# A change to a kernel

A Trainium2 kernel in raw Bass. Each change is traced through the code before it is run; then its result is given, and at the end why.

## The inputs

The reference program's inputs, by name, type and shape:

~~~text
L0_attn_x: float32 [2, 1024, 512]
L0_attn_Wq: float32 [512, 512]
L0_attn_bq: float32 [512]
L0_attn_Wk: float32 [512, 512]
L0_attn_bk: float32 [512]
L0_attn_Wv: float32 [512, 512]
L0_attn_bv: float32 [512]
L0_attn_Wo: float32 [512, 512]
L0_attn_bo: float32 [512]
L0_ffn_gate_w: float32 [1792, 512]
L0_ffn_gate_su: float32 [1792, 4]
L0_ffn_gate_sv: float32 [4, 512]
L0_ffn_up_w: float32 [1792, 512]
L0_ffn_up_su: float32 [1792, 4]
L0_ffn_up_sv: float32 [4, 512]
L0_ffn_down_w: float32 [512, 1792]
L0_ffn_down_su: float32 [512, 4]
L0_ffn_down_sv: float32 [4, 1792]
L1_attn_in_proj_w: float32 [10304, 512]
L1_attn_conv_weight: float32 [6144, 4]
L1_attn_conv_bias: float32 [6144]
L1_attn_dt_bias: float32 [64]
L1_attn_A_log: float32 [64]
L1_attn_D: float32 [64]
L1_attn_norm_weight: float32 [4096]
L1_attn_out_proj_w: float32 [512, 4096]
L1_ffn_w_gate_up: float32 [2752, 512]
L1_ffn_w_down: float32 [512, 1376]
~~~

## The kernel

This version passes the check below. Parts that the changes do not touch are left out, as marked.

~~~python
from contextlib import ExitStack
import concourse.bass as bass
from concourse import mybir
ALU = mybir.AluOpType
ACT = mybir.ActivationFunctionType
AX = mybir.AxisListType
F32 = mybir.dt.float32
F32R = mybir.dt.float32r
BF16 = mybir.dt.bfloat16
B, L, D = 2, 1024, 512
P = 128
TT = L // P
KT = D // P
HALF = 512
EPS = 1e-5
NEG = -1e30
AH, HD = 32, 16
QUAD = 4
NQ = AH // QUAD
# ... lines 20 to 26 left out
MH, MP, MN, MG, MK = 64, 64, 128, 8, 4
HPG = MH // MG
GI = HPG * MP
XT = GI // P
CT = XT + 2
UNITS = 2 * MG
CPH = HALF // P
PROJ_AT = [(0, 1), (2,), (3, 4), (5,)]
SPLIT_AT = {1: (0, 1), 2: (2,), 3: (3, 4), 4: (5,)}
W_PER_G = CT + KT + XT
PROJ_PER_B = 2 * CT * MG
XN_AT = 33752
START = 1
ATT, PROJ, FFN0, STEPS_DT, MAMBA, FFN1, PHASES = range(7)
POST, PRE = range(2)
def build(nc, x, w_attn, qk_bias, bv, bo, w_ffn0, lr0, lr0_const, w_ffn1,
          w_mamba, w_dt, conv_par, dt_bias, a_log, d_skip, out):
    ctx = ExitStack()
    with ctx:
        def sb(name, shape, dt=F32, stack=ctx):
            return stack.enter_context(nc.sbuf_tensor(name, shape, dt))
        def sem(name):
            return ctx.enter_context(nc.semaphore(name))
        banks = ctx.enter_context(nc.psum_tensor("banks", [P, 8, HALF], F32))
        bank = [banks[:, i, :] for i in range(8)]
        X = sb("X", [P, TT, D])
        Y = sb("Y", [P, TT, D])
        xhi = sb("xhi", [P, KT, L], F32R)
        xlo = sb("xlo", [P, KT, L], F32R)
        ones = sb("ones", [P, P])
        ident = sb("ident", [P, P])
        upto = sb("upto", [P, P])
        after = sb("after", [P, P])
# ... lines 60 to 122 left out
        with ExitStack() as s:
            EC, WE, ED, DTH, AHI, ALO = range(6)
            tab = sb("tab", [P, 6, TT, MH], stack=s)
            d_half = sb("d_half", [P, MH], stack=s)
            with ExitStack() as s2:
                m_raw = sb("m_raw", [P, 2, D], stack=s2)
                wx_hi = sb("wx_hi", [P, CT, D], F32R, stack=s2)
                wx_lo = sb("wx_lo", [P, CT, D], F32R, stack=s2)
                wg_hi = sb("wg_hi", [P, KT, D], F32R, stack=s2)
                wg_lo = sb("wg_lo", [P, KT, D], F32R, stack=s2)
                wy_hi = sb("wy_hi", [P, XT, D], F32R, stack=s2)
                wy_lo = sb("wy_lo", [P, XT, D], F32R, stack=s2)
                cpar = sb("cpar", [P, CT * (MK + 1) + XT], stack=s2)
                gt = sb("gt", [P, 6, TT, HPG], stack=s2)
                gd = sb("gd", [P, 2, HPG], stack=s2)
                xbc = [sb(f"xbc{i}", [P, CT, HALF], stack=s2) for i in range(2)]
# ... lines 139 to 154 left out
                x_tm = sb("x_tm", [P, GI], stack=s2)
# ... lines 156 to 158 left out
                decay = sb("decay", [P, HPG, P], stack=s2)
                xdt = sb("xdt", [P, GI], stack=s2)
                xw = sb("xw", [P, GI], stack=s2)
                xd = sb("xd", [P, GI], stack=s2)
                state = sb("state", [P, GI], stack=s2)
                g_th = sb("g_th", [P, GI], stack=s2)
                yv = sb("yv", [P, GI], stack=s2)
                ss = sb("ss", [P, 1], stack=s2)
                rg = sb("rg", [P, 1], stack=s2)
                yn = sb("yn", [P, GI], stack=s2)
                yt_hi = sb("yt_hi", [P, XT, P], F32R, stack=s2)
                yt_lo = sb("yt_lo", [P, XT, P], F32R, stack=s2)
        consts_ready = sem("consts_ready")
        phase_end = sem("phase_end")
        held_waits = sem("held_waits")
        x_in = [sem("x_in0"), sem("x_in1")]
        x_kept = [sem("x_kept0"), sem("x_kept1")]
        out_done = [sem("out_done0"), sem("out_done1")]
        var_ready, rstd_ready = [sem("post_var"), sem("pre_var")], [sem("post_rstd"), sem("pre_rstd")]
        y_normed, x_added = sem("y_normed"), sem("x_added")
        xn_ready, xt_done, xt_hi, xt_free = (sem(n) for n in ("xn_ready", "xt_done", "xt_hi", "xt_free"))
        wv_in, wv_ready, v_used = sem("wv_in"), sem("wv_ready"), sem("v_used")
        wo_in, wo_ready, at_done, at_hi, at_free, o_done, o_free = (
            sem(n) for n in ("wo_in", "wo_ready", "at_done", "at_hi", "at_free", "o_done", "o_free"))
        wqk_in, wqk_ready, wqk_used = sem("wqk_in"), sem("wqk_ready"), sem("wqk_used")
        ring_done, ring_free = sem("ring_done"), sem("ring_free")
        part_hi_ready, part_lo_ready = sem("part_hi_ready"), sem("part_lo_ready")
        stacked = [[sem(f"stacked{par}_{h}") for h in range(QUAD)] for par in range(2)]
        ones_rows = sem("ones_rows")
        mx_ready, mask_built = sem("mx_ready"), sem("mask_built")
        mt_ready, mt_in = sem("mt_ready"), sem("mt_in")
        st_done = [sem("st_done0"), sem("st_done1")]
        exp_done = [sem("exp_done0"), sem("exp_done1")]
        masked = [sem("masked0"), sem("masked1")]
        pv_done, ot_ready, o_zero = sem("pv_done"), sem("ot_ready"), sem("o_zero")
        F = [{n: sem(f"{n}_{i}") for n in (
# ... lines 195 to 197 left out
        dt_turned_mm, dt_turned_ready = sem("dt_turned_mm"), sem("dt_turned_ready")
        dt_w_in, dt_w_ready, dt_mm, dt_sum, dt_soft, dt_a, dt_cs, dt_exp = (
            sem(n) for n in ("dt_w_in", "dt_w_ready", "dt_mm", "dt_sum", "dt_soft", "dt_a", "dt_cs", "dt_exp"))
        m_raw_in = [sem("m_raw_in0"), sem("m_raw_in1")]
        m_hi, m_split, cpar_in = sem("m_hi"), sem("m_split"), sem("cpar_in")
        gt_ready, m_zero = sem("gt_ready"), sem("m_zero")
        proj_done, gate_done = sem("proj_done"), sem("gate_done")
        pre_ready, conv_ready, cth_ready, xbc_ready = (
            sem(n) for n in ("pre_ready", "conv_ready", "cth_ready", "xbc_ready"))
        gate_th, gate_used = sem("gate_th"), sem("gate_used")
# ... lines 208 to 214 stand in the diff
        yt_done, yt_hi_ready, yt_ready, mo_done, mo_used = (
            sem(n) for n in ("yt_done", "yt_hi_ready", "yt_ready", "mo_done", "mo_used"))
        st_mm, state_ready, state_dec = sem("st_mm"), sem("state_ready"), sem("state_dec")
        started = [*out_done, x_added, phase_end, *exp_done, ot_ready, mt_in, gate_used, gate_done, yn_ready, yt_ready, x_tm_ready,
                   bc_ready, d_done, decay_ready, pool_x, inter_done, inter_used, intra_done, y_ready, ss_ready,
                   mo_done, mo_used, st_mm]
        block = ctx.enter_context(nc.Block())
        def held(eng, semaphore, value):
            eng.wait_ge(semaphore, value)
            eng.sem_inc(held_waits, 1)
        def leave(eng, b, phase):
            eng.drain().then_inc(phase_end, 1)
# ... lines 227 to 229 left out
        PIECES = [(h, i, s, min((i + 1) * P - s * HALF, HALF), s == i // CPH)
                  for h in range(QUAD) for i in range(TT) for s in range(i // CPH + 1)]
        NS, NP = len(STEPS), len(PIECES)
        def blocks(n):
            s, keys = STEPS[n]
            at, out = 0, []
            for j in keys:
                lo = max(j * P - s * HALF, 0)
                out.append((j, lo, at, HALF - lo))
# ... lines 239 to 246 left out
        def attention_order():
# ... lines 248 to 280 left out
            for t in range(NQ):
                for n in range(NS):
                    for q in range(QUAD):
                        yield "score", t, n, q
                        turning = n == NS - 2 and q < 2 and t + 1 < NQ
# ... lines 286 to 304 left out
        RING_ENDS = [o[:3] for o in ORDER if o[0] in ("piece", "values_in", "maxima", "turn") or o[0] == "proj" and o[3]]
        RING = len(RING_ENDS)
# ... lines 307 to 343 left out
        def m_uses(last):
            uses = []
# ... lines 346 to 479 left out
        def _(pe):
            pe.wait_ge(consts_ready, 1)
            def three(dst, a_hi, a_lo, w_hi, w_lo, kt, first, last):
                pe.matmul(dst, a_hi(kt), w_hi(kt), start=first, stop=False)
                pe.matmul(dst, a_lo(kt), w_hi(kt), start=False, stop=False)
                return pe.matmul(dst, a_hi(kt), w_lo(kt), start=False, stop=last)
            def tokens(dst, i, w_hi, w_lo, cols=None):
                tok = slice(i * P, (i + 1) * P)
                for kt in range(KT):
                    r = three(dst, lambda k: xhi[:, k, tok], lambda k: xlo[:, k, tok],
                              lambda k: w_hi[:, k, :], lambda k: w_lo[:, k, :], kt, kt == 0, kt == KT - 1)
                return r
            def features(dst, w_hi, w_lo, s):
                tok = slice(s * HALF, (s + 1) * HALF)
                for kt in range(KT):
                    r = three(dst, lambda k: w_hi[:, k * P:(k + 1) * P], lambda k: w_lo[:, k * P:(k + 1) * P],
                              lambda k: xhi[:, k, tok], lambda k: xlo[:, k, tok], kt, kt == 0, kt == KT - 1)
                return r
# ... lines 498 to 509 left out
            def factor(b, n, p, par, m, first=False):
# ... lines 511 to 514 left out
                dst = bank[4 + (3 * par + m) % 2]
                if not (first and m < 2):
                    pe.wait_ge(f["weff"], (b * n + t) * 3 + m - 1)
                if m < 2:
                    for k in range(KT):
                        r = pe.matmul(dst[:, k * P:(k + 1) * P],
                                      f_lrc[:, m * D + k * P:m * D + (k + 1) * P],
                                      f_lr[par][:, m * P:(m + 1) * P], start=True, stop=True,
                                      skip_group_check=True)
# ... lines 524 to 527 left out
            def ffn(b, i, n, lowrank):
# ... lines 529 to 541 left out
                def down(t, par, i, middle=False):
# ... lines 543 to 547 left out
                    for i in (i, i + 1):
# ... lines 549 to 551 left out
                        tok = slice(i * P, (i + 1) * P)
# ... lines 553 to 632 left out
            with pe.Fori(0, B) as b:
# ... lines 634 to 640 left out
                for what, *arg in ORDER:
                    use = (what, *arg[:2])
                    if what == "proj":
                        f, use_f, part = arg
                        which, tok = use_f // 2, slice(use_f % 2 * HALF, (use_f % 2 + 1) * HALF)
# ... lines 646 to 724 left out
                for i in range(TT + 1):
# ... lines 726 to 732 left out
                    if i > 0:
# ... lines 734 to 738 left out
                        tokens(bank[(i - 1) % 2][:], i - 1, wo_hi, wo_lo).then_inc(o_done, 1)
# ... lines 740 to 749 left out
                def steps_in(s):
                    tok = slice(s * HALF, (s + 1) * HALF)
                    for kt in range(KT):
                        r = three(bank[6 + s][0:MH, :], lambda k: wdt_hi[:, k, :], lambda k: wdt_lo[:, k, :],
                                  lambda k: xhi[:, k, tok], lambda k: xlo[:, k, tok], kt, kt == 0, kt == KT - 1)
                    r.then_inc(dt_turned_mm, 1)
                def steps_turn(s):
                    held(pe, dt_turned_ready, b * 2 + s + 1)
                    for i in half(s):
                        pe.transpose(bank[3][:, i * MH:(i + 1) * MH], dt_turned[:, i * P:(i + 1) * P],
                                     ident[0:MH, 0:MH]).then_inc(dt_mm, 1)
# ... lines 761 to 765 left out
                def project(g, s, ft):
                    pe.wait_ge(m_split, b * (MG * W_PER_G) + g * W_PER_G + (ft + 1))
                    features(bank[ft % 2][:], wx_hi[:, ft, :], wx_lo[:, ft, :], s).then_inc(proj_done, 1)
                def bank_read(g, at, uses):
                    if at < 2:
                        pe.wait_ge(conv_ready, b * PROJ_PER_B + CT + g * (2 * CT))
                        pe.wait_ge(gate_used, START + (b * MG + g) * TT)
                        return
                    kind, n = uses[at - 2]
                    if kind == "proj":
# ... lines 776 to 792 stand in the diff
                    for q in range(2):
                        h4 = slice(q * HPG // 2, (q + 1) * HPG // 2)
                        dst = bank[4 + q][:].rearrange("p (h l) -> p h l", l=P)
                        pe.matmul(dst, after_r[:], au_hi[:, h4, :], start=True, stop=False)
                        r = pe.matmul(dst, after_r[:], au_lo[:, h4, :], start=False, stop=True)
                    r.then_inc(d_done, 1)
                def m_group(g, first, last):
                    uses = m_uses(last)
                    at = 0
                    for c in range(TT):
                        it = (b * MG + g) * TT + c
                        s, ck = c // CPH, slice(c % CPH * P, (c % CPH + 1) * P)
# ... lines 805 to 815 stand in the diff
                        pe.matmul(bank[3][:, P:2 * P], xbc[s][:, XT, ck], xbc[s][:, XT + 1, ck],
# ... lines 817 to 866 stand in the diff
                normed(b * 4 + 2, 0)
                pe.wait_ge(dt_w_ready, b + 1)
                steps_in(0)
                for ft in range(CT):
                    if ft == 1:
                        steps_turn(0)
                    if ft >= 2:
                        pe.wait_ge(conv_ready, b * PROJ_PER_B + ft - 1)
                    project(0, 0, ft)
                    if ft == 2:
# ... lines 877 to 879 left out
                    if ft == 3:
                        steps_turn(1)
                    if ft == 4:
                        decay_sums()
                        leave(pe, b, STEPS_DT)
                pe.wait_ge(dt_exp, b * 3 + 3)
                enter(pe, b, MAMBA)
                m_group(0, True, False)
                with pe.Fori(1, MG - 1) as g:
                    m_group(g, False, False)
# ... lines 890 to 898 stand in the diff
                leave(pe, b, FFN1)
        @block.scalar
        def _(act):
            act.wait_ge(consts_ready, 1)
            def turned(src):
                return src.rearrange("p (k t) -> p k t", t=P)
            def normed_y(e, tiles):
                for i in tiles:
                    if i % CPH == 0:
                        act.wait_ge(rstd_ready[POST], e * 2 + i // CPH + 1)
                    act.activation(Y[:, i, :], Y[:, i, :], ACT.Identity, scale=rstd[:, POST, i:i + 1],
                                   bias=shift[:, POST, i:i + 1]).then_inc(y_normed, 1)
            def normed_x(e, e_in_row, tiles):
                src = x_next if e_in_row == 0 else X
                last = tiles[0]
                for i in (*tiles, None):
                    if i is not None:
                        dst = xn_of(e_in_row, i // CPH)
# ... lines 917 to 920 left out
                        act.activation(dst[:, i % 2, :], src[:, i, :], ACT.Identity, scale=rstd[:, PRE, i:i + 1],
                                       bias=shift[:, PRE, i:i + 1]).then_inc(xn_ready, 1)
                    if i != tiles[0]:
                        act.wait_ge(xt_done, e * TT + last + 1)
                        act.copy(xhi[:, :, last * P:(last + 1) * P], turned(bank[4 + last % 2])).then_inc(xt_hi, 1)
                    last = i
            def ffn(b, i, n):
# ... lines 928 to 932 left out
                def hidden_hi(t, par, s, middle=False):
# ... lines 934 to 937 left out
                    act.copy(h_hi[par][:, s * HALF:(s + 1) * HALF], hf[:, s, :]).then_inc(f["hi_done"], 1)
# ... lines 939 to 978 left out
            with act.Fori(0, B) as b:
                enter(act, b, ATT)
                for what, *arg in ORDER:
# ... lines 982 to 996 left out
                    elif what == "score" and arg[2] % 2:
# ... lines 998 to 1003 left out
                        act.activation(probs[n % 2][:, 2 * p:2 * p + 2, 0:w], banks[:, 2 * p:2 * p + 2, 0:w],
                                       ACT.Exp, scale=1.0 / HD ** 0.5).then_inc(exp_done[p], 1)
                leave(act, b, ATT)
                enter(act, b, PROJ)
                for i in range(TT):
                    act.wait_ge(at_done, b * TT + i + 1)
                    act.copy(xhi[:, :, i * P:(i + 1) * P], turned(bank[2 + i % 2])).then_inc(at_hi, 1)
# ... lines 1011 to 1017 left out
                def split_hi(dst, n, g):
                    act.wait_ge(m_raw_in[n % 2], (b * (MG * W_PER_G // 2) + g * (W_PER_G // 2) + n // 2) * 16 + 16)
                    raw = m_raw[:, n % 2, :]
                    if n >= CT + KT:
                        col = CT * (MK + 1) + (n - CT - KT)
                        act.activation(raw, raw, ACT.Copy, scale=cpar[:, col:col + 1])
                        act.drain()
                    act.copy(dst, raw).then_inc(m_hi, 1)
                def before_conv(src, pi, n, s, first=False):
                    ft, par = n % CT, n % 2
                    act.wait_ge(proj_done, pi + 1)
# ... lines 1029 to 1035 left out
                def conv_tanh(pi, n, s):
                    act.wait_ge(conv_ready, pi + 1)
                    act.activation(xbc[s][:, n % CT, :], conv[n % 2][:], ACT.Tanh, scale=0.5).then_inc(cth_ready, 1)
                def turned_hi(it):
                    act.wait_ge(yt_done, it + 1)
                    act.wait_ge(mo_done, START + it)
                    act.copy(yt_hi[:], turned(bank[2])).then_inc(yt_hi_ready, 1)
                def decay_exp(it):
                    act.wait_ge(d_done, START + it + 1)
                    act.wait_ge(intra_done, START + it)
                    act.activation(decay[:].rearrange("p (a h) l -> p a (h l)", a=2), banks[:, 4:6, :], ACT.Exp
                                   ).then_inc(decay_ready, 1)
                def m_group(g, first, last):
                    uses = m_uses(last)
# ... lines 1050 to 1058 left out
                    for c in range(TT):
                        it = (b * MG + g) * TT + c
                        start = first and c == 0
                        act.wait_ge(xtr_done, it + 1)
                        act.wait_ge(pool_x, START + it)
                        act.copy(x_tm[:], bank[2]).then_inc(x_tm_ready, 1)
# ... lines 1065 to 1070 left out
                        while uses[at][0] == "proj":
                            n = uses[at][1]
# ... lines 1073 to 1078 left out
                                turned_yet = True
                                more_splits(c)
                            if n % CT:
                                conv_tanh(p0 + (n - 1), n - 1, s1)
                            if n % CT == CT - 1:
                                conv_tanh(p0 + n, n, s1)
                            at += 1
                        if start:
                            decay_exp(it)
# ... lines 1088 to 1103 stand in the diff
                            act.wait_ge(mo_done, START + it)
                            for k in range(2):
                                split_hi(wy_hi[:, k, :], CT + KT + k, g)
                        if last and c == CPH + 1:
                            normed_y(b * 4 + 2, half(0))
                        if not last:
                            if c == TT - 1:
                                for k in range(2):
                                    split_hi(wg_hi[:, k, :], CT + k, g + 1)
                            for ft in SPLIT_AT.get(c, ()):
                                act.wait_ge(proj_done, b * PROJ_PER_B + g * (2 * CT) + (CT + ft + 1))
                                split_hi(wx_hi[:, ft, :], ft, g + 1)
# ... lines 1116 to 1120 left out
                for n in range(2):
                    split_hi(wx_hi[:, n, :], n, 0)
# ... lines 1123 to 1125 left out
                for n in range(2, 4):
                    split_hi(wx_hi[:, n, :], n, 0)
# ... lines 1128 to 1135 left out
                act.drain()
                act.activation(dt_abs[:], dt_abs[:], ACT.Exp, scale=-1.0)
                act.drain()
# ... lines 1139 to 1174 left out
        def _(dve):
# ... lines 1176 to 1178 left out
            def moments(kind, h):
                own = slice(h * CPH, (h + 1) * CPH)
                dve.drain()
                for i in half(h):
                    dve.bn_aggr(mv[:, kind, i, :], stats[:, kind, i, :])
                dve.drain()
                dve.tensor_scalar(neg_mean[:, kind, own], mv[:, kind, own, 0], -1.0, None, ALU.mult)
                dve.tensor_scalar(var_eps[:, kind, own], mv[:, kind, own, 1], EPS, None, ALU.add)
                dve.drain().then_inc(var_ready[kind], 1)
            def moments_y(h, tiles=None):
                dve.drain()
# ... lines 1190 to 1197 left out
            def norm_lo(e, tiles):
                for i in tiles:
                    dve.wait_ge(xt_hi, e * TT + i + 1)
                    dve.tensor_tensor(xlo[:, :, i * P:(i + 1) * P], bank[4 + i % 2].rearrange("p (k t) -> p k t", t=P),
                                      xhi[:, :, i * P:(i + 1) * P].bitcast(F32), ALU.subtract).then_inc(xt_free, 1)
# ... lines 1203 to 1206 left out
            def scale(b, n, p, par, m):
# ... lines 1208 to 1323 left out
            with dve.Fori(0, B) as b:
# ... lines 1325 to 1328 left out
                for what, *arg in ORDER:
# ... lines 1330 to 1347 left out
                    elif what == "piece":
# ... lines 1349 to 1351 left out
                        done = b * RING + RING_ENDS.index(("piece", t, n)) + 1
# ... lines 1353 to 1381 left out
                    elif what == "turn_out":
# ... lines 1383 to 1388 left out
                        dst = Y[:, s * CPH:(s + 1) * CPH, cols].rearrange("p k (h d) -> p k h d", d=HD)
# ... lines 1390 to 1395 left out
                for i in range(TT + 1):
                    if i < TT:
                        dve.wait_ge(at_hi, b * TT + i + 1)
                        tok = slice(i * P, (i + 1) * P)
                        dve.tensor_tensor(xlo[:, :, tok], bank[2 + i % 2].rearrange("p (k t) -> p k t", t=P),
                                          xhi[:, :, tok].bitcast(F32), ALU.subtract).then_inc(at_free, 1)
                    if i > 0:
                        dve.wait_ge(o_done, b * TT + i)
                        dve.tensor_tensor(Y[:, i - 1, :], bank[(i - 1) % 2], bo_sb[:], ALU.add).then_inc(o_free, 1)
# ... lines 1405 to 1407 left out
                    if i > 0:
                        dve.drain()
# ... lines 1410 to 1425 left out
                def convolve(src, pi, n, s):
                    ft, par = n % CT, n % 2
                    dve.wait_ge(pre_ready, pi + 1)
                    for k in range(MK - 1):
                        lag, o = MK - 1 - k, ft * (MK + 1) + k
                        if s:
                            head = conv[par][:, 0:lag]
# ... lines 1433 to 1437 left out
                        if k < MK - 2:
                            dve.drain()
                    r.then_inc(conv_ready, 1)
                def twice_silu(pi, n, s):
                    dve.wait_ge(cth_ready, pi + 1)
                    dve.scalar_tensor_tensor(out=xbc[s][:, n % CT, :], in0=xbc[s][:, n % CT, :], scalar=1.0,
                                             in1=conv[n % 2][:], op0=ALU.add, op1=ALU.mult).then_inc(xbc_ready, 1)
                def masked(it):
# ... lines 1446 to 1448 left out
                    dve.drain()
                    dve.wait_ge(decay_ready, START + it + 1)
                    dve.tensor_tensor(decay[:], decay[:], cb.unsqueeze(1).broadcast_to([P, HPG, P]), ALU.mult
                                      ).then_inc(m_ready, 1)
                def turned_lo(it):
                    dve.wait_ge(yt_hi_ready, it + 1)
                    dve.tensor_tensor(yt_lo[:], bank[2].rearrange("p (k t) -> p k t", t=P), yt_hi[:].bitcast(F32),
                                      ALU.subtract).then_inc(yt_ready, 1)
                def gather(it, c, first=False):
                    dve.wait_ge(mo_done, START + it + 1)
                    if first:
                        dve.tensor_copy(Y[:, c, :], bank[3]).then_inc(mo_used, 1)
                    else:
                        dve.tensor_tensor(Y[:, c, :], bank[3], Y[:, c, :], ALU.add).then_inc(mo_used, 1)
                def by_head(t):
                    return t.rearrange("p (h d) -> p h d", d=MP)
                def tables(g, s):
                    heads = bass.ds(g * HPG, HPG)
# ... lines 1467 to 1469 left out
                    dve.tensor_copy(gd[:, s, :], d_half[:, heads]).then_inc(gt_ready, 1)
                def m_group(g, first, last):
                    uses = m_uses(last)
# ... lines 1473 to 1477 left out
                    for c in range(TT):
                        it = (b * MG + g) * TT + c
                        start = first and c == 0
                        if not start:
                            masked(it)
                        turned = start
                        while uses[at][0] == "proj":
                            n = uses[at][1]
                            s1 = 1 if n < CT else 0
                            convolve(bank[at % 2], p0 + n, n, s1)
                            if not turned:
                                turned_lo(it - 1)
                                turned = True
                            if n % CT:
                                twice_silu(p0 + (n - 1), n - 1, s1)
                            if n % CT == CT - 1:
                                twice_silu(p0 + n, n, s1)
                            at += 1
                        if start:
# ... lines 1497 to 1514 stand in the diff
                            tables(g + 1, 0)
                        if not start:
                            gather(it - 1, (c - 1) % TT, first)
                        if last and c > 0:
                            dve.drain()
                            stats_of(POST, Y, c - 1)
                        if last and c == CPH:
                            moments(POST, 0)
                        if c < TT - 1:
# ... lines 1524 to 1529 stand in the diff
                def steps_copy(s):
                    dve.wait_ge(dt_turned_mm, b * 2 + s + 1)
                    dve.tensor_copy(dt_turned[:, s * HALF:(s + 1) * HALF], bank[6 + s][0:MH, :]
                                    ).then_inc(dt_turned_ready, 1)
                def first_conv(n):
                    convolve(bank[n % 2], b * PROJ_PER_B + n, n, 0)
                def first_silu(n):
                    twice_silu(b * PROJ_PER_B + n, n, 0)
# ... lines 1538 to 1546 left out
                dve.tensor_tensor(dt_in[:], bank[3].rearrange("p (c h) -> p c h", h=MH), by_token(dtb), ALU.add
# ... lines 1548 to 1550 left out
                dve.scalar_tensor_tensor(out=dt_sp[:], in0=dt_in[:], scalar=0.0, in1=dt_sp[:],
                                         op0=ALU.max, op1=ALU.add)
                dve.tensor_scalar(neg_a[:], neg_a[:], -1.0, None, ALU.mult)
                dve.drain()
                dve.tensor_tensor(a_all[:], dt_sp[:], by_token(neg_a), ALU.mult).then_inc(dt_a, 1)
# ... lines 1556 to 1559 left out
                dve.drain()
                dve.tensor_copy(a_r[:], a_all[:])
                dve.drain()
# ... lines 1563 to 1571 left out
                dve.drain()
# ... lines 1573 to 1595 left out
        def _(pool):
# ... lines 1597 to 1600 left out
            pool.drain()
# ... lines 1602 to 1608 left out
            pool.drain()
            pool.tensor_copy(after_r[:], after[:])
            for semaphore in started:
                pool.drain().then_inc(semaphore, START)
            pool.drain().then_inc(consts_ready, 1)
            def split(hi, lo, raw):
                pool.tensor_scalar(hi, raw, 1.0, 1.0, ALU.mult, ALU.mult)
                pool.drain()
                return pool.tensor_tensor(lo, raw, hi.bitcast(F32), ALU.subtract)
            def root(kind, e, h):
# ... lines 1619 to 1621 left out
                pool.drain()
                pool.tensor_tensor(shift[:, kind, own], neg_mean[:, kind, own], rstd[:, kind, own], ALU.mult
                                   ).then_inc(rstd_ready[kind], 1)
            def add_y(e, tiles):
                for i in tiles:
                    pool.wait_ge(y_normed, e * TT + i + 1)
                    pool.tensor_tensor(X[:, i, :], X[:, i, :], Y[:, i, :], ALU.add).then_inc(x_added, 1)
# ... lines 1629 to 1699 left out
            with pool.Fori(0, B) as b:
                enter(pool, b, ATT)
                pool.memset(mask_qk[:], 0.0)
                pool.drain()
# ... lines 1704 to 1746 left out
                def split_lo(hi, lo, n, g):
                    pool.wait_ge(m_hi, b * (MG * W_PER_G) + g * W_PER_G + (n + 1))
                    pool.tensor_tensor(lo, m_raw[:, n % 2, :], hi.bitcast(F32), ALU.subtract).then_inc(m_split, 1)
                def decay_terms(c, it):
                    held(pool, d_done, START + it)
                    for dst, kind in ((au_hi, AHI), (au_lo, ALO)):
                        r = pool.affine_select(out=dst[:], in_=gt[:, kind, c, :].unsqueeze(2).broadcast_to([P, HPG, P]),
                                               compare_op=ALU.is_ge, fill=0.0, base=0, pattern=[[0, HPG], [1, P]],
                                               channel_multiplier=-1)
                    r.then_inc(au_ready, 1)
                def by_head(t):
                    return t.rearrange("p (h d) -> p h d", d=MP)
                def per_head(t):
                    return t.unsqueeze(2).broadcast_to([P, HPG, MP])
                def m_group(g, first, last):
                    sm = (b * MG + g) * (TT - 1)
                    for c in range(TT):
# ... lines 1764 to 1770 stand in the diff
                        pool.wait_ge(y_ready, START + it)
                        pool.tensor_tensor(by_head(xd[:]), by_head(x_tm[:]), per_head(gd[:, c // CPH, :]), ALU.mult
                                           ).then_inc(pool_x, 1)
                        if c == 1:
                            for k in range(2, XT):
                                split_lo(wy_hi[:, k, :], wy_lo[:, k, :], CT + KT + k, g)
                        if c == 0 and not first:
                            for k in range(2, KT):
                                split_lo(wg_hi[:, k, :], wg_lo[:, k, :], CT + k, g)
                        if c < TT - 1:
                            pool.wait_ge(state_ready, it + 1)
                            pool.wait_ge(inter_done, START + it + 1)
                            pool.tensor_tensor(by_head(state[:]), by_head(state[:]), per_head(gt[:, ED, c, :]),
                                               ALU.mult).then_inc(state_dec, 1)
# ... lines 1785 to 1792 left out
                        held(pool, ss_ready, START + it + 1)
                        pool.tensor_scalar(rg[:], ss[:], 4.0 / GI, 4 * EPS, ALU.mult, ALU.add)
                        pool.drain()
# ... lines 1796 to 1895 left out
~~~

## The check

Each version is built for the chip and then run in the instruction-level simulator with its race detector on. The run must end, and the outputs must be finite and agree with the reference within bounds. A version can fail by a data race, a semaphore race, a deadlock, NaN or inf, wrong values, a read of memory that it has not written, or a refusal by the build. The simulator fills memory that was never written with NaN and refuses most reads of bytes that still belong to an earlier tile.

## Change 1, to the kernel above

~~~diff
--- before.py
+++ after.py
@@ -208,7 +208,7 @@
         xtr_done, x_tm_ready = sem("xtr_done"), sem("x_tm_ready")
         bc_done, bc_ready = sem("bc_done"), sem("bc_ready")
         au_ready, d_done, decay_ready, m_ready = (sem(n) for n in ("au_ready", "d_done", "decay_ready", "m_ready"))
-        pool_x = sem("pool_x")
+        pool_x, xdt_ready = sem("pool_x"), sem("xdt_ready")
         inter_done, inter_used, intra_done, y_ready = (
             sem(n) for n in ("inter_done", "inter_used", "intra_done", "y_ready"))
         ss_ready, rg_ready, yn_ready = sem("ss_ready"), sem("rg_ready"), sem("yn_ready")
@@ -776,17 +776,43 @@
                         pe.wait_ge(conv_ready, b * PROJ_PER_B + CT + g * (2 * CT) + (n + 1))
                     else:
                         pe.wait_ge(gate_used, START + (b * MG + g) * TT + (n + 1))
-                def turn_out(it):
-                    pe.wait_ge(yn_ready, START + it + 1)
-                    for k in range(XT):
-                        r = pe.transpose(bank[2][:, k * P:(k + 1) * P], yn[:, k * P:(k + 1) * P], ident[:])
-                    r.then_inc(yt_done, 1)
-                def project_out(it):
+                def wide(dst, a_hi, a_lo, w_hi, w_lo, between):
+                    n = 0
+                    for kt in range(KT):
+                        for a, w in ((a_hi, w_hi), (a_lo, w_hi), (a_hi, w_lo)):
+                            r = pe.matmul(dst, a(kt), w(kt), start=n == 0, stop=n == 3 * KT - 1)
+                            if n == 3 * KT - 1:
+                                r.then_inc(between["done"], 1)
+                            if n in between:
+                                between[n]()
+                            n += 1
+                def turn_out(it, k):
+                    if k == 0:
+                        pe.wait_ge(x_tm_ready, START + it + 2)
+                        pe.wait_ge(yn_ready, START + it + 1)
+                    r = pe.transpose(bank[2][:, k * P:(k + 1) * P], yn[:, k * P:(k + 1) * P], ident[:])
+                    if k == XT - 1:
+                        r.then_inc(yt_done, 1)
+                def turn_x(it, c, k):
+                    s, ck = c // CPH, slice(c % CPH * P, (c % CPH + 1) * P)
+                    if k == 0:
+                        pe.wait_ge(x_tm_ready, START + it)
+                    r = pe.transpose(bank[2][:, k * P:(k + 1) * P], xbc[s][:, k, ck], ident[:])
+                    if k == XT - 1:
+                        r.then_inc(xtr_done, 1)
+                def head(it, h):
+                    if h == 0:
+                        pe.wait_ge(m_ready, it + 1)
+                        pe.wait_ge(xdt_ready, it + 1)
+                        pe.wait_ge(ss_ready, START + it)
+                    r = pe.matmul(bank[7][:, h * MP:(h + 1) * MP], decay[:, h, :], xdt[:, h * MP:(h + 1) * MP],
+                                  start=True, stop=True, skip_group_check=True)
+                    if h == HPG - 1:
+                        r.then_inc(intra_done, 1)
+                def project_out(it, between):
                     pe.wait_ge(yt_ready, START + it + 1)
-                    for k in range(XT):
-                        r = three(bank[3][:], lambda q: yt_hi[:, q, :], lambda q: yt_lo[:, q, :],
-                                  lambda q: wy_hi[:, q, :], lambda q: wy_lo[:, q, :], k, k == 0, k == XT - 1)
-                    r.then_inc(mo_done, 1)
+                    wide(bank[3][:], lambda q: yt_hi[:, q, :], lambda q: yt_lo[:, q, :],
+                         lambda q: wy_hi[:, q, :], lambda q: wy_lo[:, q, :], {"done": mo_done, **between})
                 def decays(it):
                     pe.wait_ge(au_ready, it + 1)
                     pe.wait_ge(decay_ready, START + it)
@@ -805,11 +831,10 @@
                         start = first and c == 0
                         if c % CPH == 0:
                             pe.wait_ge(xbc_ready, b * PROJ_PER_B + g * (2 * CT) + (s * CT + CT))
-                        pe.wait_ge(yt_ready, START + (it if start else it - 1))
-                        pe.wait_ge(x_tm_ready, START + it)
-                        for k in range(XT):
-                            r = pe.transpose(bank[2][:, k * P:(k + 1) * P], xbc[s][:, k, ck], ident[:])
-                        r.then_inc(xtr_done, 1)
+                        if c % CPH == 0 or first and c == 1:
+                            pe.wait_ge(yt_ready, START + (it if start else it - 1))
+                            for k in range(XT):
+                                turn_x(it, c, k)
                         pe.wait_ge(mo_used, START + (it if start else it - 1))
                         pe.wait_ge(bc_ready, START + it)
                         pe.transpose(bank[3][:, 0:P], xbc[s][:, XT, ck], ident[:])
@@ -817,50 +842,45 @@
                                   start=True, stop=True, skip_group_check=True).then_inc(bc_done, 1)
                         if not start:
                             decays(it)
-                        turned = start
+                        turning = {} if start else {8 + k: lambda k=k: turn_out(it - 1, k) for k in range(XT)}
                         while uses[at][0] == "proj":
                             n = uses[at][1]
                             bank_read(g, at, uses)
-                            ft = n % CT
-                            if n < CT:
-                                features(bank[at % 2][:], wx_hi[:, ft, :], wx_lo[:, ft, :], 1).then_inc(proj_done, 1)
-                            else:
+                            ft, half_ = n % CT, 1 if n < CT else 0
+                            if n >= CT:
                                 pe.wait_ge(m_split, b * (MG * W_PER_G) + (g + 1) * W_PER_G + (ft + 1))
-                                features(bank[at % 2][:], wx_hi[:, ft, :], wx_lo[:, ft, :], 0).then_inc(proj_done, 1)
+                            tok = slice(half_ * HALF, (half_ + 1) * HALF)
+                            wide(bank[at % 2][:], lambda k: wx_hi[:, ft, k * P:(k + 1) * P],
+                                 lambda k: wx_lo[:, ft, k * P:(k + 1) * P],
+                                 lambda k: xhi[:, k, tok], lambda k: xlo[:, k, tok], {"done": proj_done, **turning})
+                            turning = {}
                             at += 1
-                            if not turned:
-                                pe.wait_ge(x_tm_ready, START + it + 1)
-                                turn_out(it - 1)
-                                turned = True
                         if start:
                             decays(it)
-                        if not turned:
-                            pe.wait_ge(x_tm_ready, START + it + 1)
-                            turn_out(it - 1)
-                        bank_read(g, at, uses)
-                        if c == 0:
-                            pe.wait_ge(m_split, b * (MG * W_PER_G) + g * W_PER_G + (CT + KT))
-                        tokens(bank[at % 2][:], c, wg_hi, wg_lo).then_inc(gate_done, 1)
-                        at += 1
                         pe.wait_ge(state_ready, it + 1)
                         if c == 0:
                             pe.wait_ge(inter_used, START + it)
                         pe.matmul(bank[6][:], xbc[s][:, XT + 1, ck], state[:], start=True, stop=True
                                   ).then_inc(inter_done, 1)
-                        pe.wait_ge(m_ready, it + 1)
-                        pe.wait_ge(pool_x, START + it + 1)
-                        pe.wait_ge(ss_ready, START + it)
-                        for h in range(HPG):
-                            r = pe.matmul(bank[7][:, h * MP:(h + 1) * MP], decay[:, h, :], xdt[:, h * MP:(h + 1) * MP],
-                                          start=True, stop=True, skip_group_check=True)
-                        r.then_inc(intra_done, 1)
+                        bank_read(g, at, uses)
+                        if c == 0:
+                            pe.wait_ge(m_split, b * (MG * W_PER_G) + g * W_PER_G + (CT + KT))
+                        tok = slice(c * P, (c + 1) * P)
+                        heads = {4 + h: lambda h=h: head(it, h) for h in range(HPG)}
+                        early = {n - 8: turn for n, turn in turning.items()}
+                        wide(bank[at % 2][:], lambda k: xhi[:, k, tok], lambda k: xlo[:, k, tok],
+                             lambda k: wg_hi[:, k, :], lambda k: wg_lo[:, k, :], {"done": gate_done, **early, **heads})
+                        at += 1
                         if not start:
                             if c == 1:
                                 pe.wait_ge(m_split, b * (MG * W_PER_G) + g * W_PER_G + W_PER_G)
                             pe.wait_ge(bc_ready, START + it + 1)
-                            project_out(it - 1)
+                            ahead = (c + 1) % CPH != 0
+                            project_out(it - 1, {2 + 2 * k: lambda k=k: turn_x(it + 1, c + 1, k) for k in range(XT)}
+                                        if ahead else {})
                         if c < TT - 1:
                             pe.wait_ge(inter_used, START + it + 1)
+                            pe.wait_ge(pool_x, START + it + 1)
                             if start:
                                 pe.wait_ge(bc_ready, START + it + 1)
                             pe.matmul(bank[6][:], b_tm[:], xw[:], start=True, stop=True).then_inc(st_mm, 1)
@@ -890,9 +910,12 @@
                 m_group(MG - 1, False, True)
                 pe.wait_ge(decay_ready, START + (b + 1) * (MG * TT))
                 norm_turn(b * 4 + 3, 3, (0, 1))
-                turn_out((b + 1) * (MG * TT) - 1)
+                pe.wait_ge(yn_ready, START + (b + 1) * (MG * TT))
+                for k in range(XT):
+                    r = pe.transpose(bank[2][:, k * P:(k + 1) * P], yn[:, k * P:(k + 1) * P], ident[:])
+                r.then_inc(yt_done, 1)
                 norm_turn(b * 4 + 3, 3, (2, 3))
-                project_out((b + 1) * (MG * TT) - 1)
+                project_out((b + 1) * (MG * TT) - 1, {})
                 leave(pe, b, MAMBA)
                 enter(pe, b, FFN1)
                 ffn(b, 1, NF1, False)
@@ -1088,16 +1111,16 @@
                         if not turned_yet:
                             turned_hi(it - 1)
                             more_splits(c)
-                        act.wait_ge(gate_done, START + it + 1)
                         act.wait_ge(yn_ready, START + it)
-                        act.activation(g_th[:], bank[at % 2], ACT.Tanh, scale=0.5).then_inc(gate_th, 1)
-                        at += 1
                         act.wait_ge(inter_done, START + it + 1)
                         act.wait_ge(gt_ready, (b * MG + g) * 2 + c // CPH + 1)
                         for h in range(HPG):
                             own = slice(h * MP, (h + 1) * MP)
                             r = act.activation(yv[:, own], bank[6][:, own], ACT.Identity, scale=gt[:, EC, c, h:h + 1])
                         r.then_inc(inter_used, 1)
+                        act.wait_ge(gate_done, START + it + 1)
+                        act.activation(g_th[:], bank[at % 2], ACT.Tanh, scale=0.5).then_inc(gate_th, 1)
+                        at += 1
                         act.wait_ge(y_ready, START + it + 1)
                         act.activation(bank[7], yv[:], ACT.Square, accum_out=ss[:]).then_inc(ss_ready, 1)
                         if c == 0:
@@ -1497,18 +1520,18 @@
                             masked(it)
                         if not turned:
                             turned_lo(it - 1)
+                        dve.wait_ge(inter_used, START + it + 1)
+                        dve.wait_ge(intra_done, START + it + 1)
+                        dve.tensor_tensor(yv[:], yv[:], bank[7], ALU.add)
+                        dve.drain()
+                        dve.wait_ge(pool_x, START + it + 1)
+                        dve.tensor_tensor(yv[:], yv[:], xd[:], ALU.add).then_inc(y_ready, 1)
                         dve.wait_ge(gate_th, it + 1)
                         dve.scalar_tensor_tensor(out=g_th[:], in0=g_th[:], scalar=1.0, in1=bank[at % 2],
                                                  op0=ALU.add, op1=ALU.mult).then_inc(gate_used, 1)
                         at += 1
                         if last and c == TT - 1:
                             moments_x(b * 4 + 2, 0)
-                        dve.wait_ge(inter_used, START + it + 1)
-                        dve.wait_ge(intra_done, START + it + 1)
-                        dve.tensor_tensor(yv[:], yv[:], bank[7], ALU.add)
-                        dve.drain()
-                        dve.wait_ge(pool_x, START + it + 1)
-                        dve.tensor_tensor(yv[:], yv[:], xd[:], ALU.add).then_inc(y_ready, 1)
                         if c == 1:
                             tables(g, 1)
                         if c == TT - 2 and not last:
@@ -1524,6 +1547,7 @@
                             dve.wait_ge(st_mm, START + sm + (c + 1))
                             dve.wait_ge(state_dec, sm + (c + 1))
                             dve.tensor_tensor(state[:], state[:], bank[6], ALU.add).then_inc(state_ready, 1)
+                        dve.drain()
                         dve.wait_ge(rg_ready, it + 1)
                         dve.scalar_tensor_tensor(out=yn[:], in0=yv[:], scalar=rg[:], in1=g_th[:],
                                                  op0=ALU.mult, op1=ALU.mult).then_inc(yn_ready, 1)
@@ -1764,7 +1788,8 @@
                         it = (b * MG + g) * TT + c
                         pool.wait_ge(x_tm_ready, START + it + 1)
                         pool.wait_ge(intra_done, START + it)
-                        pool.tensor_tensor(by_head(xdt[:]), by_head(x_tm[:]), per_head(gt[:, DTH, c, :]), ALU.mult)
+                        pool.tensor_tensor(by_head(xdt[:]), by_head(x_tm[:]), per_head(gt[:, DTH, c, :]), ALU.mult
+                                           ).then_inc(xdt_ready, 1)
                         if c < TT - 1:
                             pool.wait_ge(st_mm, START + sm + c)
                             pool.tensor_tensor(by_head(xw[:]), by_head(x_tm[:]), per_head(gt[:, WE, c, :]), ALU.mult)
~~~

### Trace

1. Hunks, in order.
 - Semaphores: `xdt_ready` is added. It is not in `started`.
 - PE helpers: `wide` issues 12 matmuls with callbacks between them. `turn_out(it, k)` and `turn_x` write bank 2, `head` writes bank 7, and `project_out` writes bank 3.
 - PE loop head: the x transposes stay here only for `c % CPH == 0 or first and c == 1`.
 - PE middle: projections use `wide`. `inter_done` moves before the gate. Heads sit inside the gate, `turn_x(it + 1)` inside `project_out`, and the `pool_x` wait moves to `st_mm`.
 - PE tail: the last turn is written out and `project_out` gets `{}`.
 - ACT: the `yv` scaling moves before the gate tanh.
 - DVE: the `yv` sums move before the `g_th` product, and a drain is added before `yn`.
 - Pool: the `xdt` product increments `xdt_ready`.

2. Are all callbacks reached, once each? KT = 512/128 = 4, so n runs 0..11. GI = 8*64 = 512, so XT = 4 and HPG = 8. In a projection `turning` has keys 8..11. In the gate `early` has 0..3 and `heads` has 4..11, which are disjoint. `project_out` uses 2, 4, 6, 8. The string key "done" never equals an n. Lambdas bind `k` and `h` as defaults, and `ft`, `tok` are used at once. `start=n == 0` and `stop=n == 11` match the former group of three times four. Every count closes.

3. Does a callback spoil an open accumulation? The Trainium skill's PSUM page says that `first_mm` clears bits of the written bank and quadrants only. The open groups lie in banks 0/1 or 3, and the callbacks write 2 or 7. `bc` writes bank 3 before the `project_out` group opens. Closed.

4. Is each chunk's x turned exactly once? With `first`: c=0 at the head; c=0 is `start`, so no `project_out` runs; c=1 at the head. In c=1, (c+1)%4 = 2, so c=2 is turned ahead; c=2 turns 3. c=3 has `ahead` False, and c=4 turns at its head. c=4, 5, 6 turn 5, 6, 7, and c=7 turns none. In a later group c=0 turns at its head and its `project_out` turns c=1, while `first and c == 1` is False. `xtr_done` therefore grows by one per `it`, as ACT's `xtr_done, it + 1` needs. A chunk turned ahead is in the same half, so the `xbc_ready` wait at c=0 or c=4 covers it.

5. Bank 2 overwrites, say it=10 (c=2). `project_out(9)` first waits `yt_ready, START + 10`. That increment comes from `turned_lo(9)`, which itself waits `yt_hi_ready`, so both readers of turn 9 are done. `turn_x(11)` waits `x_tm_ready, START + 11`, the copy of chunk 10. In it=11, `turn_out(10, 0)` waits `x_tm_ready, START + 10 + 2`, the copy of chunk 11, and `yn_ready, START + 11`. At it=12 (c=4) the head waits `yt_ready, START + 11`, turn 10. At start, `yt_ready, START + it` covers the previous batch. For c=1 first the wait is START+base, and `x_tm_ready, START + base + 1` covers chunk 0. The tail turn drops the `x_tm_ready` wait, but `turn_out` of chunk c=6, issued in c=7, already held for the last copy. All overwrites are ordered.

6. Can the heads start too early? They read `decay` and `xdt`. `m_ready, it + 1` follows the mask product. `xdt_ready, it + 1` starts from 0 and counts the products themselves. Bank 7 was last written by ACT's Square of it-1, covered by `ss_ready, START + it`; DVE's read of bank 7 precedes `y_ready`, which Square waits on. `xdt` is rewritten only after `intra_done, START + it`, and `decay` likewise through `decay_exp`. `intra_done` is on head 7; the skill's TensorE page gives matmuls completing in program order, so it covers heads 0..6.

7. `xw` lost its early `pool_x` wait on PE. `pe.wait_ge(pool_x, START + it + 1)` now stands before `matmul(bank[6][:], b_tm[:], xw[:])`, and `pool_x` is on the product issued after `xw`. The skill's GPSIMD page warns that a core may start N+1 while others still write N. Each core runs its own share in turn, though, and completion of the later instruction needs all eight cores. That closes the read.

8. Bank 6: the inter matmul waits `state_ready, it + 1`, which follows DVE's read of the previous `st_mm`. At c=0, where no `st_mm` preceded, it waits `inter_used, START + it`. `st_mm` waits `inter_used, START + it + 1`, now incremented before ACT's gate wait. Ordered.

9. ACT reordering. Before writing `yv` it still waits `yn_ready, START + it`, the last read of both `yv` and `g_th`. Tanh comes later and inherits that. `ss` was read by Pool before `rg_ready`, hence before `yn_ready`. Closed.

10. DVE reordering. The first `yv` sum waits `inter_used` and `intra_done`, then a drain, then `pool_x`. `g_th` is multiplied in place after `gate_th`. Is it settled when `yn` reads it? The added `dve.drain()` before `rg_ready` closes that. Bank `at % 2` is released by `gate_used` after DVE's read, and `bank_read` still waits on it explicitly; no wait infers it from `y_ready`. `yn` is overwritten only after `turned_lo(it - 1)`, which lies behind `yt_done`.

11. Deadlock, ordinary trip. PE's gate needs m_ready(it) from DVE's `masked` at the top, xdt(it) from Pool after x_tm(it) from ACT's top, and ss(it-1). None needs gate(it). Then `gate_done` and `intra_done` release ACT and DVE. DVE waits `inter_used`, which ACT gives before waiting `gate_done`; ACT then waits `y_ready`, which DVE gives before `gate_th`. No cycle.
 `turn_out(it-1)` needs yn(it-1), whose inputs gate, heads and inter of it-1 were issued one trip earlier.

12. Deadlock at c=0. The gate waits `m_split` for wg pieces 2 and 3. Pool splits them at c=0 after `pool_x`, and ACT's `more_splits` stands beside `turned_hi(it-1)`. Were the turn still inside the gate, ACT would wait on `yt_done` from behind that `m_split` wait. `PROJ_AT[0]` is (0, 1), so c=0 appears to have projections and the turn goes into the first one, before the gate; `m_uses` itself is left out. Where no projection exists (last group, apparently c=4..7), no `m_split` wait stands before the gate, and turns at n=0..3 precede heads at 4.
 `project_out` holding `turn_x(it+1)` adds only a wait on x_tm(it), given at ACT's top. ACT's `mo_done, START + it` at c=0 is met by `project_out(it-1)` in the same trip, which needs no later ACT step. Closed.

13. `xbc` overwrites: half 1 is rewritten through projections in c=0..3, after all PE reads of c=7; half 0 from c=4. Turning ahead only moves reads earlier. `moments_x` now follows the `pool_x` wait; Pool's `xd` stands directly after `xdt` and `xw` with no variance wait, so no new cycle shows. Pool lines 1785 to 1792 are left out, but lie after `pool_x`.

14. Legality: the new PE matmuls and transposes are the old ones regrouped, with one semaphore and one DVE drain more. The semaphore total cannot be formed from the printed lines.

15. No fault was found. The riskiest new access is `turn_x(it + 1)` writing bank 2 inside `project_out(it - 1)`; `pe.wait_ge(yt_ready, START + it + 1)` at the head of `project_out` closes it, with `x_tm_ready` beside it. The forecast is a pass, with residual doubt over the omitted `m_uses` and split order.

Verdict before the run: it passes the check (chance of passing: 85 in 100).

### Result

The version passed the check. It also gave the right result on a Trainium2 chip.

## Why change 1 passed

A near version failed with a data race:

~~~text
RaceCondition: Single-core race (core 0)
READ(g_th) without proper synchronization with prior op WRITE(g_th) which is DVE instruction #1159, but this READ is only synchronized with DVE instructions through #1158.
Prior Instruction I-15462 : DVE TensorScalarPtr wait:S[gate_th]>=R[DVE_tmp_15419] out=[dt.float32@g_th_set:[[512, 128], [1, 512]]] in=[dt.float32@g_th_set:[[512, 128], [1, 512]], 1, dt.float32@banks_set:[[4096, 128], [1, 512]]] op0=AluOpType.add reverse0=False op1=AluOpType.mult reverse1=False apply_transpose=False is_tensor_scalar_addr=False is_scalar_tensor_tensor=True is_tensor_tensor_scan=False negate_second_output=False  update:S[gate_used]++1
[cut]
~~~

From that version to this one:

~~~diff
--- before.py
+++ after.py
@@ -1548,4 +1548,5 @@
                             dve.wait_ge(state_dec, sm + (c + 1))
                             dve.tensor_tensor(state[:], state[:], bank[6], ALU.add).then_inc(state_ready, 1)
+                        dve.drain()
                         dve.wait_ge(rg_ready, it + 1)
                         dve.scalar_tensor_tensor(out=yn[:], in0=yv[:], scalar=rg[:], in1=g_th[:],
~~~

The easiest place to break was DVE's in-place `g_th` product. It now comes after the `yv` sums, so the `dve.drain()` inside those sums no longer follows it. In the kernel before the change the product came first, and that drain stood between it and the `yn` product.

The wait on `rg_ready` does not cover it. That chain runs from `y_ready` through `ss_ready`, and `y_ready` is now incremented before the product. `gate_used` goes to PE, and the printed DVE lines do not wait on it. Only `last and c > 0` gives another printed drain on the way.

The added `dve.drain()` before `dve.wait_ge(rg_ready, it + 1)` closes the gap. Without that one line, the near version's message names the write of `g_th` as DVE #1159, with `update:S[gate_used]++1`, and a read synchronized only through #1158. #1158 is likely the sum that increments `y_ready`. The reader is likely the `yn` product, since the message does not name it.

The deciding rule is in the message: DVE program order alone does not order a write with a later read. The Trainium skill's VectorE page agrees, but says that one intervening DVE op removes the staleness it measured. `gather` or the `state` add always intervenes here, so harm on a chip without the drain is unclear; not run.

The trace in hindsight. The forecast was right. Step 10 decided it: it asked whether `g_th` is settled when `yn` reads it, and closed that with the added drain. It did not say why `rg_ready` no longer suffices, nor that the old drain had covered the product. Step 15 ranked `turn_x(it + 1)` on bank 2 as the riskiest access; its waits hold, but the near version broke at `g_th`.



Step 12 rested on a guess at `m_uses`, which is left out. Step 13 leaned on unprinted Pool lines, and step 14 could not total the semaphores. The pass settles for this version that the build accepts it and that neither a race nor a deadlock is reported.

To carry over. When a DVE in-place product is moved past a sum that held the only drain, check that between it and its later DVE reader stands a drain, or a wait fed by an increment on that product or on a later DVE compute instruction, since a wait fed by an earlier increment does not cover it.
